# A change to a kernel

A Trainium2 kernel in Tile for eight cores.

## The inputs

From the reference program:

~~~python
kernel_name = 'mk_prb_d2_jaxref_r8_2739e7'
~~~

The reference program's inputs, by name, type and shape, before any split over the cores:

~~~text
L0_attn_hidden_states: bfloat16 [4, 512, 256]
L0_attn_w_qkv: bfloat16 [768, 256]
L0_attn_b_qkv: bfloat16 [768]
L0_attn_w_out: bfloat16 [256, 256]
L0_attn_b_out: bfloat16 [256]
L0_ffn_gate_weight: bfloat16 [16, 256]
L0_ffn_w_gate: bfloat16 [16, 256, 176]
L0_ffn_w_up: bfloat16 [16, 256, 176]
L0_ffn_w_down: bfloat16 [16, 176, 256]
L0_ffn_ws_gate: bfloat16 [256, 352]
L0_ffn_ws_up: bfloat16 [256, 352]
L0_ffn_ws_down: bfloat16 [352, 256]
L1_attn_w_qkv: bfloat16 [384, 256]
L1_attn_b_qkv: bfloat16 [384]
L1_attn_w_out: bfloat16 [256, 256]
L1_attn_b_out: bfloat16 [256]
L1_ffn_W1: bfloat16 [7, 256, 256]
L1_ffn_Wg: bfloat16 [7, 256, 256]
L1_ffn_W2: bfloat16 [7, 256, 256]
L1_ffn_Ws1: bfloat16 [256, 256]
L1_ffn_Wsg: bfloat16 [256, 256]
L1_ffn_Ws2: bfloat16 [256, 256]
L1_ffn_gate_w: bfloat16 [256, 7]
L1_ffn_gate_b: bfloat16 [7]
L1_ffn_biases: bfloat16 [7]
~~~

## The kernel

This version passes the check below. Parts that the changes do not touch are left out, as marked.

~~~python
from contextlib import ExitStack
import concourse.bass as bass
from concourse import mybir
from concourse.libnrt import (
    PhysicalAddress,
    get_dma_mask_from_physical,
    logical_to_physical_core_id,
)
F32 = mybir.dt.float32
BF16 = mybir.dt.bfloat16
U8 = mybir.dt.uint8
F16 = mybir.dt.float16
ALU = mybir.AluOpType
ACTF = mybir.ActivationFunctionType
AX = mybir.AxisListType
ET = mybir.EngineType
GROUPS = [list(range(8))]
EPS = 1e-5
OFF = 64.0
def input_shard_spec():
    return {"L0_attn_hidden_states": (("core_a", "core_b"), None, None)}
def _route(arm, rank):
    phys = logical_to_physical_core_id(arm.logical - arm.logical % 8 + rank)
    pa = PhysicalAddress.from_phys(phys)
    return pa, get_dma_mask_from_physical(arm.pa.phys, phys)
def kernel(tc, ins, outs):
    with ExitStack() as es:
        _build(tc, ins, outs, es)
def _build(tc, ins, outs, es):
    nc = tc.nc
# ... lines 31 to 37 stand in the diff
        return ps.tile(shape, dt, name="pt", tag="t", bufs=1)
    def psum_m(shape, dt=F32):
        return ps.tile(shape, dt, name="pm", tag="m", bufs=1)
    def psum_b(shape, dt=F32):
        return ps.tile(shape, dt, name="pb", tag="accb", bufs=1)
    def psum_s(shape, dt=F32):
        return ps.tile(shape, dt, name="pss", tag="s", bufs=2)
    mm = nc.tensor.matmul
    peer0 = st([128, 2, 128], F16, "peer0")
    peer1 = st([128, 2, 128], F16, "peer1")
    gat = st([128, 7, 2, 256], BF16, "gat")
    cc = es.enter_context(tc.collective(replica_groups=GROUPS, shared_outs=[peer0[:], peer1[:], gat[:]], sems=3))
    recv0, recv1, rv = cc.sems
    dr = es.enter_context(tc.tile_pool(name="dr", bufs=1, space=bass.MemoryType.DRAM))
    V, S, G, T = nc.vector, nc.scalar, nc.gpsimd, nc.tensor
    half = nc.sync.partition_id() % 2
    x_in = ins["L0_attn_hidden_states"]
    xa = st([128, 4, 256], BF16, "xa")
    for i, off in ((0, half * 256), (1, 256 - half * 256)):
        nc.sync.dma_start(
            out=xa[:, 2 * i : 2 * i + 2, :],
            in_=x_in[0, bass.ds(off, 256), :].rearrange("(t p) h -> p t h", p=128),
        )
    wq0 = st([128, 6, 256], BF16, "wq0")
    S.dma_start(out=wq0[:], in_=ins["L0_attn_w_qkv"].rearrange("(c p) h -> p c h", p=128))
    b0row = st([128, 128], BF16, "b0row")
    V.memset(b0row[:], 0.0)
    S.dma_start(out=b0row[0:6, :], in_=ins["L0_attn_b_qkv"].rearrange("(c p) -> c p", p=128))
    wsg = st([128, 2, 352], BF16, "wsg")
    wsu = st([128, 2, 352], BF16, "wsu")
    wsd = st([128, 3, 256], BF16, "wsd")
    nc.sync.dma_start(out=wsg[:], in_=ins["L0_ffn_ws_gate"].rearrange("(k p) f -> p k f", p=128))
    nc.sync.dma_start(out=wsu[:], in_=ins["L0_ffn_ws_up"].rearrange("(k p) f -> p k f", p=128))
    gw0 = st([16, 256], BF16, "gw0")
    nc.sync.dma_start(out=gw0[:], in_=ins["L0_ffn_gate_weight"][:, :])
    wo0 = st([128, 2, 256], BF16, "wo0")
    nc.sync.dma_start(out=wo0[:], in_=ins["L0_attn_w_out"].rearrange("(c p) h -> p c h", p=128))
    bo0 = st([128, 256], BF16, "bo0")
    nc.sync.dma_start(out=bo0[:], in_=ins["L0_attn_b_out"][:].partition_broadcast(128))
    wg = st([128, 2, 16, 176], BF16, "wg")
    wu = st([128, 2, 16, 176], BF16, "wu")
    wd = st([128, 22, 256], BF16, "wd")
# ... lines 80 to 82 left out
    for i in range(4):
        e0, e1 = eb[i : i + 2]
        for dst, name in ((wg, "L0_ffn_w_gate"), (wu, "L0_ffn_w_up")):
            for k in range(2):
                nc.sync.dma_start(
                    out=dst[:, k, e0:e1, :],
                    in_=ins[name][e0:e1, 128 * k : 128 * k + 128, :].rearrange("e p f -> p e f"),
                )
        if i == 0:
            nc.sync.dma_start(
                out=wsd[:, 0:2, :], in_=ins["L0_ffn_ws_down"][0:256, :].rearrange("(c p) h -> p c h", p=128)
            )
            nc.sync.dma_start(out=wsd[0:96, 2, :], in_=ins["L0_ffn_ws_down"][256:352, :])
        c0, c1 = cb[i : i + 2]
        nc.sync.dma_start(out=wd[:, c0:c1, :], in_=wd_v[:, c0:c1, :])
# ... lines 98 to 100 left out
    w1o = st([128, 2, 256], BF16, "w1o")
    nc.sync.dma_start(out=w1o[:], in_=ins["L1_attn_w_out"].rearrange("(c p) h -> p c h", p=128))
# ... lines 103 to 105 left out
    bo1 = st([128, 256], BF16, "bo1")
    bv1 = st([128, 64], BF16, "bv1")
    gb1 = st([128, 7], BF16, "gb1")
    bs1 = st([128, 7], BF16, "bs1")
# ... lines 110 to 117 left out
    nc.sync.dma_start(out=gb1[:], in_=ins["L1_ffn_gate_b"][:].partition_broadcast(128))
    nc.sync.dma_start(out=bs1[:], in_=ins["L1_ffn_biases"][:].partition_broadcast(128))
    nc.sync.dma_start(out=bv1[:], in_=b1[320:384].partition_broadcast(128))
    W1 = st([128, 8, 2, 256], BF16, "W1")
    Wg = st([128, 8, 2, 256], BF16, "Wg")
    W2 = st([128, 8, 2, 256], BF16, "W2")
    for dst, name in ((W1, "L1_ffn_Ws1"), (Wg, "L1_ffn_Wsg"), (W2, "L1_ffn_Ws2")):
        nc.sync.dma_start(out=dst[:, 7, :, :], in_=ins[name].rearrange("(k p) f -> p k f", p=128))
    for dst, name in ((W1, "L1_ffn_W1"), (Wg, "L1_ffn_Wg"), (W2, "L1_ffn_W2")):
        nc.sync.dma_start(out=dst[:, 0:7, :, :], in_=ins[name].rearrange("e (k p) f -> p e k f", p=128))
    nc.sync.dma_start(out=bo1[:], in_=ins["L1_attn_b_out"][:].partition_broadcast(128))
    id32 = st([128, 128], F32, "id32")
    id16 = st([128, 128], F16, "id16")
    idb = st([128, 128], BF16, "idb")
    idm = st([128, 128], BF16, "idm")
    for t, v in ((id16, 1.0), (idb, 1.0), (id32, 1.0), (idm, 1.0 / 64)):
        G.memset(t[:], 0.0)
        G.affine_select(
            out=t[:], in_=t[:], compare_op=ALU.not_equal, fill=v, base=0, pattern=[[-1, 128]], channel_multiplier=1
        )
# ... lines 138 to 144 stand in the diff
    V.memset(Wz1[:], 0.0)
    sel = st([128, 2816], F16, "sel")
    for lo, hi in ((0, 768), (768, 1792), (1792, 2816)):
        v = sel[:, lo:hi]
        G.memset(v, 1.0)
        G.affine_select(
            out=v, in_=v, compare_op=ALU.is_ge, fill=0.0, base=lo, pattern=[[1, hi - lo]], channel_multiplier=-176
        )
        G.affine_select(
            out=v, in_=v, compare_op=ALU.is_ge, fill=0.0, base=175 - lo, pattern=[[-1, hi - lo]],
            channel_multiplier=176,
        )
    ones8 = st([128, 128], BF16, "ones8")
    V.memset(ones8[:], 0.0)
    V.memset(ones8[:].rearrange("p (r e) -> p r e", r=4)[:, :, 0:8], 1.0)
    bd = st([128, 4, 32], BF16, "bd")
    bdsel = st([128, 4, 32], BF16, "bdsel")
    G.memset(bdsel[:], 0.0)
    for r in range(4):
        G.memset(bdsel[32 * r : 32 * r + 1, r, :], 1.0)
    offc = st([128, 1], F32, "offc")
    mpad = [st([128, 4, 128], BF16, f"mpad{i}") for i in range(2)]
    for t in mpad:
        G.memset(t[:], 0.0)
    wqp = st([128, 2, 8, 128], BF16, "wqp")
    G.memset(wqp[:], 0.0)
    wkp = st([128, 2, 2, 128], BF16, "wkp")
# ... lines 172 to 189 stand in the diff
    xnT32 = st([128, 2, 256], F32, "xnT32")
    A = st([128, 2, 256], F16, "A")
    woT = st([128, 2, 256], BF16, "woT")
    M0 = st([128, 2, 256], F16, "M0")
    kb = st([128, 2], F32, "kb")
    rb0 = st([128, 256], F32, "rb0")
    b0c = st([128, 6], BF16, "b0c")
# ... lines 197 to 358 stand in the diff
        for t in range(2):
            G.tensor_tensor(xr[:, t, :], xa[:, t, :], rb0[:], ALU.add)
    PT0 = st([128, 4, 256], F16, "PT0")
    ctxT0 = st([128, 2, 256], F16, "ctxT0")
    def pt_trans(qt):
# ... lines 364 to 382 stand in the diff
    w1oT = st([128, 2, 256], BF16, "w1oT")
    gw1f = st([128, 2, 7], F32, "gw1f")
    def prep_q():
        pt = psum_t([128, 2, 3, 128], BF16)
        for k in range(2):
            for oc in range(3):
                T.transpose(pt[:, k, oc, :], w1q[:, oc, 128 * k : 128 * k + 128], idb[:])
        for k in range(2):
            for a in range(2):
                S.copy(
                    wqp[:, k, 4 * a : 4 * a + 4, :].rearrange("p j (r e) -> p j r e", r=4)[:, :, :, 0:8],
                    pt[:, k, a, :].rearrange("p (r j d) -> p j r d", r=4, j=4),
                )
            S.copy(
                wkp[:, k, :, :].rearrange("p a (r e) -> p a r e", r=4)[:, :, :, 0:8],
                pt[:, k, 2, 0:64].rearrange("p (a r d) -> p a r d", a=2, r=4),
            )
        S.copy(wv1[:], pt[:, :, 2, 64:128])
    def prep_b():
        pt = psum_t([128, 10])
        mm(pt[:], brow[:].rearrange("p r e -> p (r e)"), idb[:, 0:10], start=True, stop=True)
        V.tensor_copy(bq1[:], pt[:, 0:8])
# ... lines 405 to 438 stand in the diff
    yT = st([128, 2, 2, 128], F16, "yT")
# ... lines 440 to 457 stand in the diff
        dst = qT[:, a, :, 128 * t : 128 * t + 128]
        if eng is V:
            V.tensor_tensor(dst, pq[:], bq1[:, 4 * a : 4 * a + 4].unsqueeze(2).to_broadcast([128, 4, 128]), ALU.add)
# ... lines 461 to 479 stand in the diff
    nm = st([128, 2, 256], F32, "nm")
# ... lines 481 to 521 stand in the diff
    s1 = st([128, 2], F32, "s1")
    pr1 = st([128, 2, 7], F32, "pr1")
    bp1 = st([128, 2, 8], F32, "bp1")
    mx1 = st([128, 2, 8], F32, "mx1")
# ... lines 526 to 562 stand in the diff
        wdr = dr.tile([8, 256], BF16, name="wdr")
        nc.sync.dma_start(out=wdr[:], in_=WT1[:])
        nc.sync.dma_start(
# ... lines 566 to 592 stand in the diff
        V.scalar_tensor_tensor(qv, pt[:], offc[:, 0:1], qv, ALU.add, ALU.add)
    PTs = {}
    def st_mm(s, kt):
        u, rp = divmod(s, 2)
        qt, a = units[u]
        if kt == 0:
            PTs[s] = wk.tile([128, 4, 2, 4, 128], BF16, name="PT", tag="PT", bufs=2)
        p = psum_s([128, 2, 512])
        for ri in range(2):
            r = 2 * rp + ri
# ... lines 603 to 608 stand in the diff
        pt = psum_t([128, 2, 4, 9])
        for ri in range(2):
            for j in range(4):
# ... lines 612 to 669 stand in the diff
    for arm in tc.SwitchCoreId([ET.Pool, ET.SP], n=128):
        r = arm.logical % 8
        if r == 0:
            cc.wait_entry_barrier(synchronizes=[gat[:]])
            nc.sync.dma_start(out=ov[:, 0, :, :], in_=xo[:])
            n = 0
            for o in range(1, 8):
                src = logical_to_physical_core_id(arm.logical + o)
                n += bin(get_dma_mask_from_physical(src, arm.pa.phys)).count("1")
            cc.wait_inc(rv, n, acquire=[gat[:]])
            nc.sync.dma_start(out=ov[:, 1:8, :, :], in_=gat[:])
        else:
            pa_, mask = _route(arm, 0)
            cc.remote_dma(gat[:, r - 1, :, :], xo[:], remote_sem=rv, pid=pa_.pnc, routing_id=pa_.rid, dma_engine_mask=mask)
~~~

## The check

Each version is built for the chip and then run in the instruction-level simulator with its race detector on. The run must end, and the outputs must be finite and agree with the reference within bounds. A version can fail by a data race, a semaphore race, a deadlock, NaN or inf, wrong values, a read of memory that it has not written, or a refusal by the build. The simulator fills memory that was never written with NaN and refuses most reads of bytes that still belong to an earlier tile. Tile gives a tile its slot at its first write; tiles of one tag take their slots in the order in which the code first writes them, while other ready work may be reordered; a deadlock over slots is found when the kernel is built.

## Change 1, to the kernel above

~~~diff
--- before.py
+++ after.py
@@ -31,7 +31,7 @@
     cst = es.enter_context(tc.sbuf_pool(name="cst", bufs=1))
     wk = es.enter_context(tc.sbuf_pool(name="wk", bufs=2))
     ps = es.enter_context(tc.psum_pool(name="ps", bufs=1))
-    es.enter_context(tc.manual_schedule(engines={ET.PE}))
+    es.enter_context(tc.manual_schedule(engines={ET.PE, ET.DVE, ET.Activation}))
     def st(shape, dt, name):
         return cst.tile(shape, dt, name=name, tag=name)
     def psum_t(shape, dt=F32):
@@ -138,7 +138,6 @@
     epst = st([128, 1], F32, "epst")
     V.memset(epst[:], EPS)
     col8 = st([128, 1], F32, "col8")
-    V.tensor_reduce(col8[:], id32[:, 8::32], AX.X, ALU.add)
     Wz = st([128, 2, 128], F16, "Wz")
     V.memset(Wz[:], 0.0)
     Wz1 = st([128, 2, 128], BF16, "Wz1")
@@ -172,18 +171,12 @@
     G.memset(wkp[:], 0.0)
     vp = st([128, 4, 8, 9], BF16, "vp")
     G.memset(vp[:], 1.0)
-    def ln_stats(src, tiles, tag):
-        n = len(tiles)
-        stt = wk.tile([128, n, 6], F32, name="stt", tag=tag + "st")
-        mv = wk.tile([128, n, 2], F32, name="mv", tag=tag + "mv")
-        for i, t in enumerate(tiles):
-            V.bn_stats(stt[:, i, :], src[:, t, :])
-        for i in range(n):
-            V.bn_aggr(mv[:, i, :], stt[:, i, :])
-        rs = wk.tile([128, n], F32, name="rs", tag=tag + "rs")
+    def bn(src, t, stt, i):
+        V.bn_stats(stt[:, i, :], src[:, t, :])
+    def rstd(rs, mv):
         S.activation(rs[:], mv[:, :, 1], ACTF.Sqrt, bias=epst[:])
-        V.reciprocal(rs[:], rs[:])
-        return mv, rs
+    def norm_to(dst, src, mv, rs, t, i):
+        V.tensor_scalar(dst[:, t, :], src[:, t, :], mv[:, i, 0:1], rs[:, i : i + 1], ALU.subtract, ALU.mult)
     xn = st([128, 4, 256], F16, "xn")
     xn32 = st([128, 2, 256], F32, "xn32")
     xnT = st([128, 2, 512], F16, "xnT")
@@ -197,162 +190,119 @@
     gT0 = st([128, 2, 16], F32, "gT0")
     tmpT = st([128, 2, 256], F16, "tmpT")
     xr = st([128, 2, 256], F32, "xr")
+    stt = [st([128, 2, 6], F32, f"stt{i}") for i in range(2)]
+    mv = [st([128, 2, 2], F32, f"mv{i}") for i in range(2)]
+    rs = [st([128, 2], F32, f"rs{i}") for i in range(2)]
+    nmr = st([128, 2], F32, "nmr")
     pa = psum_m([128, 2, 256])
     for h1 in range(2):
         for o in range(2):
             mm(pa[:, h1, :], wq0[:, o, 128 * h1 : 128 * h1 + 128], wq0[:, 2 + o, :], start=o == 0, stop=o == 1)
-    stats = []
-    for hv in range(2):
-        mv, rs = ln_stats(xa, [2 * hv, 2 * hv + 1], f"l0{hv}")
-        for t in range(2):
-            V.tensor_scalar(
-                xn[:, 2 * hv + t, :], xa[:, 2 * hv + t, :], mv[:, t, 0:1], rs[:, t : t + 1], ALU.subtract, ALU.mult
-            )
-        stats.append((mv, rs))
-    S.activation(A[:], pa[:], ACTF.Copy, scale=1.0 / 16)
-    pt = psum_t([128, 6])
-    mm(pt[:], b0row[:], idb[:, 0:6], start=True, stop=True)
-    V.tensor_copy(b0c[:], pt[:])
+    pb0 = psum_b([128, 6])
+    mm(pb0[:], b0row[:], idb[:, 0:6], start=True, stop=True)
+    bn(xa, 0, stt[0], 0)
+    bn(xa, 1, stt[0], 1)
+    V.bn_aggr(mv[0][:, 0, :], stt[0][:, 0, :])
+    V.bn_aggr(mv[0][:, 1, :], stt[0][:, 1, :])
+    rstd(rs[0], mv[0])
+    V.tensor_reduce(col8[:], id32[:, 8::32], AX.X, ALU.add)
+    bn(xa, 2, stt[1], 0)
+    S.copy(A[:], pa[:])
+    V.reciprocal(rs[0][:], rs[0][:])
+    norm_to(xn, xa, mv[0], rs[0], 0, 0)
+    norm_to(xn, xa, mv[0], rs[0], 1, 1)
+    V.scalar_tensor_tensor(nmr[:], mv[0][:, :, 0], -1.0, rs[0][:], ALU.mult, ALU.mult)
+    V.tensor_copy(b0c[:], pb0[:])
+    for t in range(2):
+        S.activation(xn32[:, t, :], xa[:, t, :], ACTF.Identity, bias=nmr[:, t : t + 1], scale=rs[0][:, t : t + 1])
+    bn(xa, 3, stt[1], 1)
+    V.bn_aggr(mv[1][:, 0, :], stt[1][:, 0, :])
+    V.bn_aggr(mv[1][:, 1, :], stt[1][:, 1, :])
+    rstd(rs[1], mv[1])
     def x_transposes(hv):
         pt = psum_t([128, 2, 2, 128], F16)
         for t in range(2):
             for k in range(2):
                 T.transpose(pt[:, k, t, :], xn[:, 2 * hv + t, 128 * k : 128 * k + 128], id16[:])
         V.tensor_copy(xnT[:, :, 256 * hv : 256 * hv + 256], pt[:].rearrange("p k t c -> p k (t c)"))
-    def transpose2(dst, src):
-        pt = psum_t([128, 2, 2, 128], BF16)
+    def transpose2(dst, src, psum, cp):
+        pt = psum([128, 2, 2, 128], BF16)
         for oc in range(2):
             for k in range(2):
                 T.transpose(pt[:, k, oc, :], src[:, oc, 128 * k : 128 * k + 128], idb[:])
-        S.copy(dst[:], pt[:].rearrange("p k o c -> p k (o c)"))
+        cp(dst[:], pt[:].rearrange("p k o c -> p k (o c)"))
     x_transposes(0)
-    pb = psum_t([128, 2])
+    pkb = psum_b([128, 2])
     for h2 in range(2):
         for o in range(2):
-            mm(pb[:, h2 : h2 + 1], wq0[:, 2 + o, 128 * h2 : 128 * h2 + 128], b0c[:, o : o + 1], start=o == 0, stop=o == 1)
-    V.tensor_scalar(kb[:], pb[:], 1.0 / 16, None, ALU.mult)
-    pt = psum_m([128, 2, 256])
+            mm(pkb[:, h2 : h2 + 1], wq0[:, 2 + o, 128 * h2 : 128 * h2 + 128], b0c[:, o : o + 1], start=o == 0, stop=o == 1)
+    V.tensor_scalar(kb[:], pkb[:], 1.0 / 16, None, ALU.mult)
+    ptm = psum_m([128, 2, 256])
     for h2 in range(2):
         for h1 in range(2):
-            mm(pt[:, h2, :], A[:, h1, 128 * h2 : 128 * h2 + 128], xnT[:, h1, 0:256], start=h1 == 0, stop=h1 == 1)
+            mm(ptm[:, h2, :], A[:, h1, 128 * h2 : 128 * h2 + 128], xnT[:, h1, 0:256], start=h1 == 0, stop=h1 == 1)
+    V.reciprocal(rs[1][:], rs[1][:])
+    norm_to(xn, xa, mv[1], rs[1], 2, 0)
+    norm_to(xn, xa, mv[1], rs[1], 3, 1)
     for h2 in range(2):
-        V.tensor_scalar(tmpT[:, h2, :], pt[:, h2, :], kb[:, h2 : h2 + 1], None, ALU.add)
+        V.tensor_scalar(tmpT[:, h2, :], ptm[:, h2, :], 1.0 / 16, kb[:, h2 : h2 + 1], ALU.mult, ALU.add)
     x_transposes(1)
-    def moe_up(wgate, wup, cols, rhs, dt, tag, bufs):
-        s = psum_s([128, 2, 2, 256])
-        for which, w in ((0, wgate), (1, wup)):
-            for ci, (c, n) in enumerate(cols):
-                for k in range(2):
-                    mm(s[0:n, which, ci, :], w(k, c, n), rhs(k), start=k == 0, stop=k == 1)
-        nn = len(cols)
-        n = cols[0][1]
-        sl = wk.tile([128, 2, 256], dt, name="sl", tag=tag + "sl", bufs=3)
-        t = wk.tile([128, 2, 256], dt, name="tt", tag=tag + "tt", bufs=bufs)
-        S.activation(sl[0:n, 0:nn, :], s[0:n, 0, 0:nn, :], ACTF.Silu)
-        V.tensor_tensor(t[0:n, 0:nn, :], s[0:n, 1, 0:nn, :], sl[0:n, 0:nn, :], ALU.mult)
-        return t
-    wgf = wg[:].rearrange("p k e f -> p k (e f)")
-    wuf = wu[:].rearrange("p k e f -> p k (e f)")
-    acc0 = [
-        ps.tile([128, 256], F32, name="acc00", tag="acc", bufs=1),
-        ps.tile([128, 256], F32, name="acc01", tag="accb", bufs=1),
-    ]
-    st0 = [False, False]
-    WT0 = st([128, 256], F16, "WT0")
-    rhs0 = lambda k: xnT[:, k, 0:256]
-    tts = {}
-    def up0(i):
-        if i < 2:
-            cols = [(0, 128), (128, 128)] if i == 0 else [(256, 96)]
-            tts[i] = moe_up(
-                lambda k, c, n: wsg[:, k, c : c + n], lambda k, c, n: wsu[:, k, c : c + n], cols, rhs0, F16, "e0", 8
-            )
-        else:
-            c = 256 * (i - 2)
-            tts[i] = moe_up(
-                lambda k, c, n: wgf[:, k, c : c + n], lambda k, c, n: wuf[:, k, c : c + n],
-                [(c, 128), (c + 128, 128)], rhs0, F16, "e0", 8,
-            )
-    def wb0(i):
-        if i < 2:
-            return
-        wb = psum_m([128, 2, 256])
-        for ci in range(2):
-            c = 256 * (i - 2) + 128 * ci
-            mm(wb[:, ci, :], sel[:, c : c + 128], WT0[:], start=True, stop=True)
-        a = wk.tile([128, 2, 256], F16, name="aa", tag="e0aa", bufs=12)
-        V.tensor_tensor(a[:], wb[:], tts[i][:], ALU.mult)
-        tts[i] = a
-    def down0(i, qt, last=False):
-        if i == 0:
-            ch = [(wsd[:, 0, :], 128), (wsd[:, 1, :], 128)]
-        elif i == 1:
-            ch = [(wsd[0:96, 2, :], 96)]
-        else:
-            ch = [(wd[:, 2 * i - 4, :], 128), (wd[:, 2 * i - 3, :], 128)]
-        for ci, (w, n) in enumerate(ch):
-            mm(acc0[qt][:], tts[i][0:n, ci, 128 * qt : 128 * qt + 128], w,
-               start=not st0[qt], stop=last and ci == len(ch) - 1, skip_group_check=True)
-            st0[qt] = True
-    up0(0)
+    pg = psum_b([128, 2, 16], BF16)
+    for k in range(2):
+        T.transpose(pg[:, k, :], gw0[:, 128 * k : 128 * k + 128], idb[0:16, 0:16])
+    V.tensor_copy(gT0[:], pg[:])
+    p32 = psum_m([128, 2, 2, 128], F32)
+    for t in range(2):
+        for k in range(2):
+            T.transpose(p32[:, k, t, :], xn32[:, t, 128 * k : 128 * k + 128], id32[:])
+    S.copy(xnT32[:], p32[:].rearrange("p k t c -> p k (t c)"))
     P0 = st([128, 2, 512], F16, "P0")
     nm0 = st([128, 2], F32, "nm0")
     sm0 = st([128, 2], F32, "sm0")
-    psc = psum_s([128, 2, 512])
+    psc = [psum_b([128, 512]), psum_t([128, 512])]
     for qt in range(2):
         for k in range(2):
-            mm(psc[:, qt, :], tmpT[:, k, 128 * qt : 128 * qt + 128], xnT[:, k, :], start=k == 0, stop=k == 1)
-        V.tensor_reduce(nm0[:, qt : qt + 1], psc[:, qt, :], AX.X, ALU.max, negate=True)
-        S.activation(P0[:, qt, :], psc[:, qt, :], ACTF.Exp, bias=nm0[:, qt : qt + 1], accum_out=sm0[:, qt : qt + 1])
-        V.reciprocal(sm0[:, qt : qt + 1], sm0[:, qt : qt + 1])
+            mm(psc[qt][:], tmpT[:, k, 128 * qt : 128 * qt + 128], xnT[:, k, :], start=k == 0, stop=k == 1)
+    for qt in range(2):
+        V.tensor_reduce(nm0[:, qt : qt + 1], psc[qt][:], AX.X, ALU.max, negate=True)
+        S.activation(P0[:, qt, :], psc[qt][:], ACTF.Exp, bias=nm0[:, qt : qt + 1], accum_out=sm0[:, qt : qt + 1])
+    plg = psum_m([128, 2, 16])
+    for qt in range(2):
+        for k in range(2):
+            mm(plg[:, qt, :], xnT32[:, k, 128 * qt : 128 * qt + 128], gT0[:, k, :], start=k == 0, stop=k == 1)
+    lg0 = st([128, 2, 16], F32, "lg0")
+    mx0 = st([128, 2, 8], F32, "mx0")
+    ng0 = st([128, 2], F32, "ng0")
+    sg0 = st([128, 2], F32, "sg0")
+    ex0 = st([128, 2, 16], F32, "ex0")
+    Wt0 = st([128, 2, 16], F32, "Wt0")
+    WT0 = st([128, 256], F16, "WT0")
+    V.tensor_copy(lg0[:], plg[:])
+    for qt in range(2):
+        V.max(mx0[:, qt, :], lg0[:, qt, :])
+    V.tensor_scalar(ng0[:], mx0[:, :, 0], -1.0, None, ALU.mult)
+    for qt in range(2):
+        S.activation(ex0[:, qt, :], lg0[:, qt, :], ACTF.Exp, bias=ng0[:, qt : qt + 1], accum_out=sg0[:, qt : qt + 1])
+    V.reciprocal(sm0[:], sm0[:])
+    for qt in range(2):
         V.tensor_scalar(P0[:, qt, :], P0[:, qt, :], sm0[:, qt : qt + 1], None, ALU.mult)
-    for t in range(2):
-        mv, rs = stats[0]
-        V.tensor_scalar(xn32[:, t, :], xa[:, t, :], mv[:, t, 0:1], rs[:, t : t + 1], ALU.subtract, ALU.mult)
-    def gate_t():
-        pg = psum_t([128, 2, 16], BF16)
-        for k in range(2):
-            T.transpose(pg[:, k, :], gw0[:, 128 * k : 128 * k + 128], idb[0:16, 0:16])
-        V.tensor_copy(gT0[:], pg[:])
-        pt = psum_m([128, 2, 2, 128], F32)
-        for t in range(2):
-            for k in range(2):
-                T.transpose(pt[:, k, t, :], xn32[:, t, 128 * k : 128 * k + 128], id32[:])
-        S.copy(xnT32[:], pt[:].rearrange("p k t c -> p k (t c)"))
-    def gate_l():
-        plg = psum_t([128, 2, 16])
-        for qt in range(2):
-            for k in range(2):
-                mm(plg[:, qt, :], xnT32[:, k, 128 * qt : 128 * qt + 128], gT0[:, k, :], start=k == 0, stop=k == 1)
-        lg0 = st([128, 2, 16], F32, "lg0")
-        V.tensor_copy(lg0[:], plg[:])
-        mx0 = st([128, 2, 8], F32, "mx0")
-        ng0 = st([128, 2], F32, "ng0")
-        sg0 = st([128, 2], F32, "sg0")
-        ex0 = st([128, 2, 16], F32, "ex0")
-        Wt0 = st([128, 2, 16], F32, "Wt0")
-        for qt in range(2):
-            V.max(mx0[:, qt, :], lg0[:, qt, :])
-        V.tensor_scalar(ng0[:], mx0[:, :, 0], -1.0, None, ALU.mult)
-        for qt in range(2):
-            S.activation(ex0[:, qt, :], lg0[:, qt, :], ACTF.Exp, bias=ng0[:, qt : qt + 1], accum_out=sg0[:, qt : qt + 1])
-        V.reciprocal(sg0[:], sg0[:])
-        for qt in range(2):
-            V.scalar_tensor_tensor(Wt0[:, qt, :], lg0[:, qt, :], mx0[:, qt, 3:4], ex0[:, qt, :], ALU.is_ge, ALU.mult)
-            V.tensor_scalar(Wz[:, qt, 0:16], Wt0[:, qt, :], sg0[:, qt : qt + 1], None, ALU.mult)
+    V.reciprocal(sg0[:], sg0[:])
+    for qt in range(2):
+        V.scalar_tensor_tensor(Wt0[:, qt, :], lg0[:, qt, :], mx0[:, qt, 3:4], ex0[:, qt, :], ALU.is_ge, ALU.mult)
+        V.tensor_scalar(Wz[:, qt, 0:16], Wt0[:, qt, :], sg0[:, qt : qt + 1], None, ALU.mult)
     def gate_w():
         pt = psum_t([128, 2, 128])
         for qt in range(2):
             mm(pt[:, qt, :], Wz[:, qt, :], id16[:], start=True, stop=True)
         V.tensor_copy(WT0[:], pt[:].rearrange("p q c -> p (q c)"))
     def m0_mm():
-        pm_ = psum_m([128, 2, 256])
+        pm_ = psum_t([128, 2, 256])
         for h1 in range(2):
             for o in range(2):
                 mm(pm_[:, h1, :], wq0[:, 4 + o, 128 * h1 : 128 * h1 + 128], woT[:, o, :], start=o == 0, stop=o == 1)
         S.copy(M0[:], pm_[:])
     def rb_mm():
-        pb = psum_m([128, 256])
+        pb = psum_t([128, 256])
         for o in range(2):
             mm(pb[:], b0c[:, 4 + o : 5 + o].to_broadcast([128, 128]), woT[:, o, :], start=o == 0, stop=o == 1)
         V.tensor_tensor(rb0[:], pb[:], bo0[:], ALU.add)
@@ -364,19 +314,71 @@
         pt = psum_t([128, 4, 128], F16)
         for kt in range(4):
             T.transpose(pt[:, kt, :], P0[:, qt, 128 * kt : 128 * kt + 128], id16[:])
-        V.tensor_copy(PT0[:, :, 128 * qt : 128 * qt + 128], pt[:])
+        S.copy(PT0[:, :, 128 * qt : 128 * qt + 128], pt[:])
     def ctx_mm():
         pt = psum_t([128, 2, 256])
         for h in range(2):
             for kt in range(4):
                 mm(pt[:, h, :], xn[:, kt, 128 * h : 128 * h + 128], PT0[:, kt, :], start=kt == 0, stop=kt == 3)
         S.copy(ctxT0[:], pt[:])
+    def up_mm(s, wgate, wup, cols, rhs, tok):
+        for which, w in ((0, wgate), (1, wup)):
+            for ci, (c, n) in enumerate(cols):
+                for k in range(2):
+                    mm(s[0:n, which, ci, tok], w(k, c, n), rhs(k), start=k == 0, stop=k == 1)
+    wgf = wg[:].rearrange("p k e f -> p k (e f)")
+    wuf = wu[:].rearrange("p k e f -> p k (e f)")
+    acc0 = [None, None]
+    st0 = [False, False]
+    pairs = {}
+    def acc_of(qt):
+        if acc0[qt] is None:
+            acc0[qt] = ps.tile([128, 256], F32, name=f"acc0{qt}", tag=("acc", "accb")[qt], bufs=1)
+        return acc0[qt]
     def att_out():
         for qt in range(2):
             for h in range(2):
-                mm(acc0[qt][:], ctxT0[:, h, 128 * qt : 128 * qt + 128], M0[:, h, :],
+                mm(acc_of(qt)[:], ctxT0[:, h, 128 * qt : 128 * qt + 128], M0[:, h, :],
                    start=not st0[qt], stop=False, skip_group_check=True)
                 st0[qt] = True
+    def up0(i):
+        s = psum_s([128, 2, 2, 256])
+        if i < 2:
+            cols = [(0, 128), (128, 128)] if i == 0 else [(256, 96)]
+            wa, wb_ = (lambda k, c, n: wsg[:, k, c : c + n]), (lambda k, c, n: wsu[:, k, c : c + n])
+        else:
+            c = 256 * (i - 2)
+            cols = [(c, 128), (c + 128, 128)]
+            wa, wb_ = (lambda k, c, n: wgf[:, k, c : c + n]), (lambda k, c, n: wuf[:, k, c : c + n])
+        up_mm(s, wa, wb_, cols, lambda k: xnT[:, k, 0:256], slice(0, 256))
+        n, nn = cols[0][1], len(cols)
+        sl = wk.tile([128, 2, 256], F16, name="sl", tag="e0sl", bufs=3)
+        S.activation(sl[0:n, 0:nn, :], s[0:n, 0, 0:nn, :], ACTF.Silu)
+        pairs[i] = (s, sl, n, nn)
+    def t0(i):
+        s, sl, n, nn = pairs[i]
+        t = wk.tile([128, 2, 256], F16, name="tt", tag="e0tt", bufs=4)
+        V.tensor_tensor(t[0:n, 0:nn, :], s[0:n, 1, 0:nn, :], sl[0:n, 0:nn, :], ALU.mult)
+        pairs[i] = t
+    def wb0(i):
+        wb = psum_m([128, 2, 256])
+        for ci in range(2):
+            c = 256 * (i - 2) + 128 * ci
+            mm(wb[:, ci, :], sel[:, c : c + 128], WT0[:], start=True, stop=True)
+        a = wk.tile([128, 2, 256], F16, name="aa", tag="e0aa", bufs=11)
+        V.tensor_tensor(a[:], wb[:], pairs[i][:], ALU.mult)
+        pairs[i] = a
+    def down0(i, qt, last=False):
+        if i == 0:
+            ch = [(wsd[:, 0, :], 128), (wsd[:, 1, :], 128)]
+        elif i == 1:
+            ch = [(wsd[0:96, 2, :], 96)]
+        else:
+            ch = [(wd[:, 2 * i - 4, :], 128), (wd[:, 2 * i - 3, :], 128)]
+        for ci, (w, n) in enumerate(ch):
+            mm(acc_of(qt)[:], pairs[i][0:n, ci, 128 * qt : 128 * qt + 128], w,
+               start=not st0[qt], stop=last and ci == len(ch) - 1, skip_group_check=True)
+            st0[qt] = True
     wv1 = st([128, 2, 64], BF16, "wv1")
     bq1 = st([128, 8], F32, "bq1")
     bk1 = st([128, 2], F32, "bk1")
@@ -405,34 +407,43 @@
         V.scalar_tensor_tensor(bk1[:], col8[:].to_broadcast([128, 2]), 64.0, pt[:, 8:10], ALU.mult, ALU.add)
         V.tensor_copy(gw1f[:], gw1[:])
         V.tensor_scalar(offc[:], col8[:], -OFF * 8.0 ** 0.5 / 64, None, ALU.mult)
+        G.tensor_scalar(W2[:, 7, :, :], W2[:, 7, :, :], 0.5, None, ALU.mult)
+    def prep_bd():
         pt = psum_t([128, 128])
         mm(pt[:], ones8[:], bdsel[:].rearrange("p r e -> p (r e)"), start=True, stop=True)
         V.tensor_copy(bd[:].rearrange("p r e -> p (r e)"), pt[:])
+    NP = 13
+    HOLD = 6
     extra = {
-        1: [gate_t],
-        2: [lambda: transpose2(woT, wo0)],
-        3: [gate_l, lambda: pt_trans(0)],
-        4: [m0_mm, lambda: pt_trans(1)],
-        5: [gate_w, ctx_mm],
-        6: [rb_mm, lambda: wb0(2)],
-        7: [att_out, lambda: wb0(3), lambda: down0(0, 0), lambda: down0(1, 0), lambda: down0(2, 0)],
-        8: [lambda: wb0(4), lambda: wb0(5), lambda: down0(0, 1), lambda: down0(1, 1), lambda: down0(3, 0)],
-        9: [lambda: wb0(6), lambda: wb0(7), lambda: down0(4, 0), lambda: down0(5, 0), lambda: prep_q()],
-        10: [lambda: wb0(8), lambda: wb0(9), lambda: down0(6, 0), lambda: down0(7, 0)],
-        11: [lambda: wb0(10), lambda: down0(8, 0), lambda: down0(9, 0), prep_b, lambda: transpose2(w1oT, w1o)],
-        12: [lambda: wb0(11), lambda: down0(10, 0), lambda: down0(2, 1), lambda: down0(3, 1)],
+        0: [lambda: transpose2(woT, wo0, psum_m, S.copy)],
+        1: [gate_w],
+        2: [lambda: pt_trans(0)],
+        3: [lambda: pt_trans(1)],
+        4: [m0_mm],
+        5: [ctx_mm],
+        6: [rb_mm],
+        7: [att_out],
+        8: [prep_q],
+        9: [prep_b],
+        10: [prep_bd],
+        11: [lambda: transpose2(w1oT, w1o, psum_t, S.copy)],
     }
-    NP = 13
-    for i in range(1, NP):
+    for i in range(NP):
         up0(i)
         for f in extra.get(i, []):
             f()
-    wb0(12)
-    down0(11, 0)
-    down0(4, 1)
-    down0(12, 0, last=True)
-    for i in range(5, NP):
-        down0(i, 1, last=i == NP - 1)
+        if i - 1 >= 2:
+            wb0(i - 1)
+        t0(i)
+        if i - 2 >= 0:
+            down0(i - 2, 0)
+            if i - 2 < HOLD:
+                down0(i - 2, 1)
+    down0(NP - 2, 0)
+    wb0(NP - 1)
+    for i in range(HOLD, HOLD + 3):
+        down0(i, 1)
+    down0(NP - 1, 0, last=True)
     x1 = st([128, 2, 256], F32, "x1")
     y32 = st([128, 2, 256], F32, "y32")
     yT32 = st([128, 2, 2, 128], F32, "yT32")
@@ -440,18 +451,27 @@
     qT = st([128, 2, 4, 256], F16, "qT")
     kT = st([128, 2, 512], F16, "kT")
     SC = 8.0 ** -0.5
-    def norm1(t):
+    def x1_stats(t):
         V.tensor_tensor(x1[:, t, :], acc0[t][:], xr[:, t, :], ALU.add)
-        mv, rs = ln_stats(x1, [t], f"l1{t}")
-        V.tensor_scalar(y32[:, t, :], x1[:, t, :], mv[:, 0, 0:1], rs[:, 0:1], ALU.subtract, ALU.mult)
+        bn(x1, t, stt[0], t)
+        V.bn_aggr(mv[0][:, t, :], stt[0][:, t, :])
+        S.activation(rs[1][:, t : t + 1], mv[0][:, t, 1:2], ACTF.Sqrt, bias=epst[:])
+    def y_norm(t):
+        V.reciprocal(rs[1][:, t : t + 1], rs[1][:, t : t + 1])
+        V.tensor_scalar(y32[:, t, :], x1[:, t, :], mv[0][:, t, 0:1], rs[1][:, t : t + 1], ALU.subtract, ALU.mult)
+        G.tensor_tensor(x1[:, t, :], x1[:, t, :], bo1[:], ALU.add)
+    def y_trans(t):
         pt = psum_m([128, 2, 128], F32)
         for k in range(2):
             T.transpose(pt[:, k, :], y32[:, t, 128 * k : 128 * k + 128], id32[:])
         V.tensor_copy(yT[:, t, :, :], pt[:])
         S.copy(yT32[:, t, :, :], pt[:])
-        G.tensor_tensor(x1[:, t, :], x1[:, t, :], bo1[:], ALU.add)
-    def q_proj(t, a, eng):
-        pq = psum_m([128, 4, 128])
+    def send(t, dst, sem):
+        for arm in tc.SwitchCoreId([ET.Pool], n=128):
+            pa_, mask = _route(arm, (arm.logical % 8) ^ 1)
+            cc.remote_dma(dst[:], yT[:, t, :, :], remote_sem=sem, pid=pa_.pnc, routing_id=pa_.rid, dma_engine_mask=mask)
+    def q_proj(t, a, psum, eng):
+        pq = psum([128, 4, 128])
         for j in range(4):
             for k in range(2):
                 mm(pq[:, j, :], wqp[:, k, 4 * a + j, :], yT[:, t, k, :], start=k == 0, stop=k == 1)
@@ -461,19 +481,23 @@
         else:
             for j in range(4):
                 S.activation(dst[:, j, :], pq[:, j, :], ACTF.Identity, bias=bq1[:, 4 * a + j : 4 * a + j + 1])
-    def kv_proj(src, blk):
-        pk = psum_t([128, 2, 128])
+    def kv_mm(src, psum):
+        p = psum([128, 320])
         for a in range(2):
             for k in range(2):
-                mm(pk[:, a, :], wkp[:, k, a, :], src[:, k, :], start=k == 0, stop=k == 1)
+                mm(p[:, 128 * a : 128 * a + 128], wkp[:, k, a, :], src[:, k, :], start=k == 0, stop=k == 1)
+        for k in range(2):
+            mm(p[:, 256:320], src[:, k, :], wv1[:, k, :], start=k == 0, stop=k == 1)
+        return p
+    def k_ev(p, blk):
         V.tensor_tensor(
-            kT[:, :, 128 * blk : 128 * blk + 128], pk[:], bk1[:].unsqueeze(2).to_broadcast([128, 2, 128]), ALU.add
+            kT[:, :, 128 * blk : 128 * blk + 128], p[:, 0:256].rearrange("p (a c) -> p a c", a=2),
+            bk1[:].unsqueeze(2).to_broadcast([128, 2, 128]), ALU.add,
         )
-        pv = psum_m([128, 64])
-        for k in range(2):
-            mm(pv[:], src[:, k, :], wv1[:, k, :], start=k == 0, stop=k == 1)
+    def v_ev(p, blk):
         V.tensor_tensor(
-            vp[:, blk, :, 0:8], pv[:].rearrange("p (g d) -> p g d", g=8), bv1[:].rearrange("p (g d) -> p g d", g=8), ALU.add
+            vp[:, blk, :, 0:8], p[:, 256:320].rearrange("p (g d) -> p g d", g=8),
+            bv1[:].rearrange("p (g d) -> p g d", g=8), ALU.add,
         )
     sq = st([128, 2, 512], BF16, "sq")
     n2 = st([128, 2, 256], F32, "n2")
@@ -481,41 +505,11 @@
     mk = st([128, 2, 256], U8, "mk")
     ks = st([128, 2, 256], F16, "ks")
     bdm = bd[:].rearrange("p r e -> p (r e)")
-    def norms(hv):
-        pn = psum_b([128, 2, 256])
+    def norms(hv, psum):
+        pn = psum([128, 2, 256])
         for a in range(2):
             mm(pn[:, a, :], bdm, sq[:, a, 256 * hv : 256 * hv + 256], start=True, stop=True)
         return pn
-    def select_own():
-        G.tensor_tensor(sq[:, :, 0:256], kT[:, :, 0:256], kT[:, :, 0:256], ALU.mult)
-        pn = norms(0)
-        S.copy(n2[:], pn[:])
-    def select_peer():
-        V.tensor_tensor(sq[:, :, 256:512], kT[:, :, 256:512], kT[:, :, 256:512], ALU.mult)
-        S.copy(ks[:], kT[:, :, 256:512])
-        pn = norms(1)
-        V.tensor_tensor(mk[:], n2[:], pn[:], ALU.is_ge)
-        V.tensor_tensor(nm[:], n2[:], pn[:], ALU.max)
-        V.copy_predicated(ks[:], mk[:], kT[:, :, 0:256])
-        V.tensor_tensor(mk[:, :, 0:128], nm[:, :, 128:256], nm[:, :, 0:128], ALU.is_ge)
-        V.copy_predicated(ks[:, :, 0:128], mk[:, :, 0:128], ks[:, :, 128:256])
-    def send(t, dst, sem):
-        for arm in tc.SwitchCoreId([ET.Pool], n=128):
-            pa_, mask = _route(arm, (arm.logical % 8) ^ 1)
-            cc.remote_dma(dst[:], yT[:, t, :, :], remote_sem=sem, pid=pa_.pnc, routing_id=pa_.rid, dma_engine_mask=mask)
-    norm1(0)
-    send(0, peer0, recv0)
-    q_proj(0, 0, V)
-    kv_proj(yT[:, 0, :, :], 0)
-    norm1(1)
-    send(1, peer1, recv1)
-    cc.wait_inc(recv0, 16, acquire=[peer0[:]])
-    cc.wait_inc(recv1, 16, acquire=[peer1[:]])
-    kv_proj(yT[:, 1, :, :], 1)
-    plg = psum_t([128, 2, 8])
-    for qt in range(2):
-        for k in range(2):
-            mm(plg[:, qt, 0:7], yT32[:, qt, k, :], gw1f[:, k, :], start=k == 0, stop=k == 1)
     lg1 = st([128, 2, 7], F32, "lg1")
     ex1 = st([128, 2, 7], F32, "ex1")
     ng1 = st([128, 2], F32, "ng1")
@@ -526,37 +520,64 @@
     w1s = st([128, 2], F32, "w1s")
     Wt1 = st([128, 2, 7], F32, "Wt1")
     G.memset(bp1[:], -1.0e30)
-    V.tensor_tensor(lg1[:], plg[:, :, 0:7], gb1[:].unsqueeze(1).to_broadcast([128, 2, 7]), ALU.add)
-    V.tensor_reduce(ng1[:], lg1[:], AX.X, ALU.max, negate=True)
-    for qt in range(2):
-        S.activation(ex1[:, qt, :], lg1[:, qt, :], ACTF.Exp, bias=ng1[:, qt : qt + 1], accum_out=s1[:, qt : qt + 1])
-    V.reciprocal(s1[:], s1[:])
-    for qt in range(2):
-        V.tensor_scalar(pr1[:, qt, :], ex1[:, qt, :], s1[:, qt : qt + 1], None, ALU.mult)
-    V.tensor_tensor(bp1[:, :, 0:7], pr1[:], bs1[:].unsqueeze(1).to_broadcast([128, 2, 7]), ALU.add)
-    for qt in range(2):
-        V.max(mx1[:, qt, :], bp1[:, qt, :])
-        V.scalar_tensor_tensor(
-            Wt1[:, qt, :], bp1[:, qt, 0:7], mx1[:, qt, 2:3], pr1[:, qt, :], ALU.is_ge, ALU.mult,
-            accum_out=w1s[:, qt : qt + 1],
-        )
-    V.reciprocal(w1s[:], w1s[:])
-    for qt in range(2):
-        V.tensor_scalar(Wz1[:, qt, 0:7], Wt1[:, qt, :], w1s[:, qt : qt + 1], None, ALU.mult)
-    acc1 = ps.tile([128, 2, 256], F32, name="acc1", tag="acc", bufs=1)
+    def gate1_a(psum):
+        plg = psum([128, 2, 8])
+        for qt in range(2):
+            for k in range(2):
+                mm(plg[:, qt, 0:7], yT32[:, qt, k, :], gw1f[:, k, :], start=k == 0, stop=k == 1)
+        V.tensor_tensor(lg1[:], plg[:, :, 0:7], gb1[:].unsqueeze(1).to_broadcast([128, 2, 7]), ALU.add)
+        V.tensor_reduce(ng1[:], lg1[:], AX.X, ALU.max, negate=True)
+        for qt in range(2):
+            S.activation(ex1[:, qt, :], lg1[:, qt, :], ACTF.Exp, bias=ng1[:, qt : qt + 1], accum_out=s1[:, qt : qt + 1])
+    def gate1_b():
+        V.reciprocal(s1[:], s1[:])
+        for qt in range(2):
+            V.tensor_scalar(pr1[:, qt, :], ex1[:, qt, :], s1[:, qt : qt + 1], None, ALU.mult)
+        V.tensor_tensor(bp1[:, :, 0:7], pr1[:], bs1[:].unsqueeze(1).to_broadcast([128, 2, 7]), ALU.add)
+        for qt in range(2):
+            V.max(mx1[:, qt, :], bp1[:, qt, :])
+            V.scalar_tensor_tensor(
+                Wt1[:, qt, :], bp1[:, qt, 0:7], mx1[:, qt, 2:3], pr1[:, qt, :], ALU.is_ge, ALU.mult,
+                accum_out=w1s[:, qt : qt + 1],
+            )
+        V.reciprocal(w1s[:], w1s[:])
+        for qt in range(2):
+            V.tensor_scalar(Wz1[:, qt, 0:7], Wt1[:, qt, :], w1s[:, qt : qt + 1], 0.5, ALU.mult, ALU.mult)
     started = [False]
+    accs = [None]
     ctx1 = st([128, 2, 256], F16, "ctx1")
-    t1s = {}
-    yrhs = lambda k: yT[:, :, k, :]
-    def up1(e):
-        t1s[e] = moe_up(
-            lambda k, c, n: W1[:, e, k, c : c + n], lambda k, c, n: Wg[:, e, k, c : c + n],
-            [(0, 128), (128, 128)], yrhs, BF16, "e1", 8,
-        )
+    tt1 = st([128, 8, 2, 256], BF16, "tt1")
+    ups = {}
     WT1 = st([8, 256], BF16, "WT1")
     WB1 = st([128, 7, 256], BF16, "WB1")
-    def wb1():
-        pt = psum_t([128, 2, 128])
+    def up1_mm(e, toks):
+        if e not in ups:
+            ups[e] = psum_s([128, 2, 2, 256])
+        for t in toks:
+            up_mm(
+                ups[e], lambda k, c, n: W1[:, e, k, c : c + n], lambda k, c, n: Wg[:, e, k, c : c + n],
+                [(0, 128), (128, 128)], (lambda k: yT[:, :, k, :]) if t is None else (lambda k: yT[:, t, k, :]),
+                slice(0, 256) if t is None else slice(128 * t, 128 * t + 128),
+            )
+    def act1(e):
+        s = ups[e]
+        th = wk.tile([128, 2, 256], F32, name="th", tag="e1th", bufs=2)
+        w = wk.tile([128, 2, 256], F32, name="w", tag="e1w", bufs=2)
+        S.activation(th[:], s[:, 0, :, :], ACTF.Tanh, scale=0.5)
+        V.scalar_tensor_tensor(w[:], th[:], 1.0, s[:, 0, :, :], ALU.add, ALU.mult)
+        V.tensor_tensor(tt1[:, e, :, :], s[:, 1, :, :], w[:], ALU.mult)
+    def half1(e, ci):
+        s = psum_m([128, 2, 256])
+        for which, wt in ((0, W1), (1, Wg)):
+            for k in range(2):
+                mm(s[:, which, :], wt[:, e, k, 128 * ci : 128 * ci + 128], yT[:, :, k, :], start=k == 0, stop=k == 1)
+        th = wk.tile([128, 256], F32, name="thh", tag="e1thh", bufs=2)
+        w = wk.tile([128, 256], F32, name="wh", tag="e1wh", bufs=2)
+        S.activation(th[:], s[:, 0, :], ACTF.Tanh, scale=0.5)
+        V.scalar_tensor_tensor(w[:], th[:], 1.0, s[:, 0, :], ALU.add, ALU.mult)
+        V.tensor_tensor(tt1[:, e, ci, :], s[:, 1, :], w[:], ALU.mult)
+    def wb1(psum):
+        pt = psum([128, 2, 128])
         for qt in range(2):
             mm(pt[:, qt, :], Wz1[:, qt, :], idb[:], start=True, stop=True)
         V.tensor_copy(WT1[:], pt[0:8, :, :].rearrange("p q c -> p (q c)"))
@@ -566,27 +587,33 @@
             out=WB1[:].rearrange("p e t -> p (e t)"),
             in_=wdr[0:7, :].rearrange("e t -> (e t)").partition_broadcast(128),
         )
+    a1s = {}
     def mul1(e):
+        if e == 7:
+            a1s[e] = tt1[:, 7, :, :]
+            return
         a = wk.tile([128, 2, 256], BF16, name="a1", tag="e1aa", bufs=7)
-        G.tensor_tensor(a[:], t1s[e][:], WB1[:, e, :].unsqueeze(1).to_broadcast([128, 2, 256]), ALU.mult)
-        t1s[e] = a
-    def down1(e):
+        G.tensor_tensor(a[:], tt1[:, e, :, :], WB1[:, e, :].unsqueeze(1).to_broadcast([128, 2, 256]), ALU.mult)
+        a1s[e] = a[:]
+    def down1(e, last=False):
+        if accs[0] is None:
+            accs[0] = ps.tile([128, 2, 256], F32, name="acc1", tag="acc", bufs=1)
         for ci in range(2):
             for qt in range(2):
-                mm(acc1[:, qt, :], t1s[e][:, ci, 128 * qt : 128 * qt + 128], W2[:, e, ci, :],
-                   start=not started[0], stop=False, skip_group_check=True)
+                mm(accs[0][:, qt, :], a1s[e][:, ci, 128 * qt : 128 * qt + 128], W2[:, e, ci, :],
+                   start=not started[0], stop=last and ci == 1 and qt == 1, skip_group_check=True)
                 started[0] = True
     units = [(0, 0), (0, 1), (1, 0), (1, 1)]
-    def max_part(u, r):
+    def max_part(u, r, psum):
         qt, a = units[u]
-        p = (psum_m if r % 2 else psum_b)([128, 4, 128])
+        p = psum([128, 4, 128])
         for j in range(4):
             mm(p[:, j, :], qT[32 * r : 32 * r + 9, a, j, 128 * qt : 128 * qt + 128],
                ks[32 * r : 32 * r + 9, a, 0:128], start=True, stop=True)
         V.tensor_reduce(mpad[u % 2][:, :, 32 * r + 8], p[:], AX.X, ALU.max, negate=True)
-    def max_add(u):
+    def max_add(u, psum):
         qt, a = units[u]
-        pt = psum_t([128, 4, 128])
+        pt = psum([128, 4, 128])
         for j in range(4):
             mm(pt[:, j, :], mpad[u % 2][:, j, :], idm[:], start=True, stop=True)
         qv = qT[:, a, :, 128 * qt : 128 * qt + 128]
@@ -603,6 +630,7 @@
             mm(p[:, ri, :], kT[32 * r : 32 * r + 9, a, 128 * kt : 128 * kt + 128],
                qT[32 * r : 32 * r + 9, a, :, 128 * qt : 128 * qt + 128], start=True, stop=True)
         S.activation(PTs[s][:, kt, :, :, :], p[:].rearrange("p r (j q) -> p r j q", j=4), ACTF.Exp, scale=SC)
+    rcs = st([128, 8, 2, 4], F32, "rcs")
     def av_mm(s):
         u, rp = divmod(s, 2)
         qt, a = units[u]
@@ -612,58 +640,113 @@
                 for kt in range(4):
                     mm(pt[:, ri, j, :], PTs[s][:, kt, ri, j, :], vp[:, kt, 4 * a + 2 * rp + ri, :],
                        start=kt == 0, stop=kt == 3)
-        rc = wk.tile([128, 2, 4], F32, name="rc", tag="rc")
-        V.reciprocal(rc[:], pt[:, :, :, 8])
+        rc = rcs[:, s, :, :]
+        V.reciprocal(rc, pt[:, :, :, 8])
         g0 = 4 * a + 2 * rp
         dst = ctx1[:, qt, 32 * g0 : 32 * g0 + 64].rearrange("p (r j d) -> p r j d", r=2, j=4)
-        V.tensor_tensor(dst, pt[:, :, :, 0:8], rc[:].unsqueeze(3).to_broadcast([128, 2, 4, 8]), ALU.mult)
+        V.tensor_tensor(dst, pt[:, :, :, 0:8], rc.unsqueeze(3).to_broadcast([128, 2, 4, 8]), ALU.mult)
     xo = st([128, 2, 256], BF16, "xo")
     ctxT = st([128, 2, 2, 128], F16, "ctxT")
+    def moe_add():
+        for qt in range(2):
+            V.tensor_tensor(x1[:, qt, :], accs[0][:, qt, :], x1[:, qt, :], ALU.add)
     def out_proj(qt):
         pt = psum_t([128, 2, 128], F16)
         for k in range(2):
             T.transpose(pt[:, k, :], ctx1[:, qt, 128 * k : 128 * k + 128], id16[:])
         V.tensor_copy(ctxT[:, qt, :, :], pt[:])
-        for k in range(2):
-            mm(acc1[:, qt, :], ctxT[:, qt, k, :], w1oT[:, k, :], start=False, stop=k == 1, skip_group_check=True)
-        V.tensor_tensor(xo[:, qt, :], acc1[:, qt, :], x1[:, qt, :], ALU.add)
-    up1(7)
-    q_proj(0, 1, S)
-    select_own()
-    up1(0)
-    wb1()
-    kv_proj(peer0, 2)
-    kv_proj(peer1, 3)
-    up1(1)
-    select_peer()
-    q_proj(1, 0, V)
-    q_proj(1, 1, S)
-    up1(2)
-    for j in range(4):
-        max_part(0, j)
-    up1(3)
-    max_add(0)
-    up1(4)
-    up1(5)
-    up1(6)
-    for e in range(7):
+        po = psum_b([128, 256])
+        for k in range(2):
+            mm(po[:], ctxT[:, qt, k, :], w1oT[:, k, :], start=k == 0, stop=k == 1)
+        V.tensor_tensor(xo[:, qt, :], po[:], x1[:, qt, :], ALU.add)
+    x1_stats(0)
+    y_norm(0)
+    for i in range(HOLD + 3, NP):
+        down0(i, 1, last=i == NP - 1)
+    y_trans(0)
+    x1_stats(1)
+    send(0, peer0, recv0)
+    q_proj(0, 0, psum_t, S)
+    up1_mm(7, [0])
+    y_norm(1)
+    y_trans(1)
+    send(1, peer1, recv1)
+    pk0 = kv_mm(yT[:, 0, :, :], psum_b)
+    k_ev(pk0, 0)
+    v_ev(pk0, 0)
+    up1_mm(7, [1])
+    pk1 = kv_mm(yT[:, 1, :, :], psum_t)
+    k_ev(pk1, 1)
+    G.tensor_tensor(sq[:, :, 0:256], kT[:, :, 0:256], kT[:, :, 0:256], ALU.mult)
+    v_ev(pk1, 1)
+    gate1_a(psum_m)
+    act1(7)
+    cc.wait_inc(recv0, 16, acquire=[peer0[:]])
+    cc.wait_inc(recv1, 16, acquire=[peer1[:]])
+    up1_mm(0, [None])
+    q_proj(0, 1, psum_b, S)
+    gate1_b()
+    pn = norms(0, psum_t)
+    S.copy(n2[:], pn[:])
+    act1(0)
+    wb1(psum_m)
+    up1_mm(1, [None])
+    pk2 = kv_mm(peer0, psum_b)
+    pk3 = kv_mm(peer1, psum_t)
+    k_ev(pk2, 2)
+    k_ev(pk3, 3)
+    V.tensor_tensor(sq[:, :, 256:512], kT[:, :, 256:512], kT[:, :, 256:512], ALU.mult)
+    S.copy(ks[:], kT[:, :, 256:512])
+    pn = norms(1, psum_m)
+    V.tensor_tensor(mk[:], n2[:], pn[:], ALU.is_ge)
+    V.tensor_tensor(nm[:], n2[:], pn[:], ALU.max)
+    V.copy_predicated(ks[:], mk[:], kT[:, :, 0:256])
+    V.tensor_tensor(mk[:, :, 0:128], nm[:, :, 128:256], nm[:, :, 0:128], ALU.is_ge)
+    V.copy_predicated(ks[:, :, 0:128], mk[:, :, 0:128], ks[:, :, 128:256])
+    v_ev(pk2, 2)
+    v_ev(pk3, 3)
+    up1_mm(2, [None])
+    act1(1)
+    q_proj(1, 0, psum_t, S)
+    max_part(0, 0, psum_b)
+    max_part(0, 1, psum_m)
+    max_part(0, 2, psum_b)
+    max_part(0, 3, psum_m)
+    act1(2)
+    up1_mm(3, [None])
+    max_add(0, psum_t)
+    act1(3)
+    q_proj(1, 1, psum_b, S)
+    up1_mm(4, [None])
+    act1(4)
+    mul1(7)
+    for e in range(5):
         mul1(e)
-    downs = [7, 0, 1, 2, 3, 4, 5, 6]
+    fill = {
+        (0, 0): [lambda: max_part(1, 0, psum_b), lambda: max_part(1, 1, psum_b)],
+        (0, 1): [lambda: max_part(1, 2, psum_b), lambda: max_part(1, 3, psum_b)],
+        (1, 0): [lambda: max_add(1, psum_b), lambda: down1(7)],
+        (1, 1): [lambda: half1(5, 0), lambda: down1(0)],
+        (2, 0): [lambda: max_part(2, 0, psum_b), lambda: max_part(2, 1, psum_b), lambda: half1(5, 1), lambda: down1(1)],
+        (2, 1): [lambda: max_part(2, 2, psum_b), lambda: max_part(2, 3, psum_b), lambda: mul1(5), lambda: down1(2)],
+        (3, 0): [lambda: max_add(2, psum_b), lambda: half1(6, 0), lambda: down1(3)],
+        (3, 1): [lambda: half1(6, 1), lambda: mul1(6), lambda: down1(4)],
+        (4, 0): [lambda: max_part(3, 0, psum_b), lambda: max_part(3, 1, psum_b), lambda: down1(5)],
+        (4, 1): [lambda: max_part(3, 2, psum_b), lambda: max_part(3, 3, psum_b), lambda: down1(6, last=True)],
+        (5, 0): [lambda: max_add(3, psum_b), moe_add],
+        (5, 1): [lambda: out_proj(0)],
+    }
     for s in range(8):
-        u, rp = divmod(s, 2)
-        for kt in range(4):
-            st_mm(s, kt)
-            if rp == 0 and u < 3:
-                max_part(u + 1, kt)
-        if s >= 1 and s <= 4:
-            down1(downs[2 * s - 2])
-            down1(downs[2 * s - 1])
+        st_mm(s, 0)
+        st_mm(s, 1)
         if s >= 1:
             av_mm(s - 1)
-        if rp == 0 and u < 3:
-            max_add(u + 1)
-        if s == 4:
-            out_proj(0)
+        st_mm(s, 2)
+        for f in fill.get((s, 0), []):
+            f()
+        st_mm(s, 3)
+        for f in fill.get((s, 1), []):
+            f()
     av_mm(7)
     out_proj(1)
     ov = outs[0].rearrange("b s h -> (b s) h").rearrange("(r t p) h -> p r t h", t=2, p=128)
~~~

### Trace

1. Hunks in order.
- `manual_schedule` now fixes code order on PE, DVE and ACT.
- The `col8` reduce moves down.
- `ln_stats` becomes `bn`, `rstd` and `norm_to`, with constant tiles `stt`, `mv`, `rs`, `nmr`.
- Layer 0 attention and gate run before the expert loop. The 1/16 moves from `A` to `tmpT`, and scores use `accb` and `t` instead of `s`.
- `moe_up` splits into `up0` and `t0`. `e0tt` goes 8 to 4, `e0aa` 12 to 11, and `acc0` becomes lazy.
- The loop over `NP` is rewritten with `HOLD`.
- Layer 1 helpers take a PSUM tag. Silu becomes Tanh with factor 0.5. `tt1`, `half1`, `rcs` and `moe_add` are new, and `out_proj` gets its own PSUM tile.
- The attention loop takes a `fill` table.

2. With three engines in code order, a cycle needs a tile whose first write precedes, in code, the last read of the tile before it in its slot. Layer 0 prologue:
- Tag m: `pa` (read by `S.copy(A...)`), `ptm` (two `tmpT` writes), `p32` (`S.copy(xnT32...)`), `plg` (`lg0`), then `transpose2(woT...)`.
- Tag accb: `pb0` (`b0c`), `pkb` (`kb`), `pg` (`gT0`), `psc[0]` (reduce and Exp), then `acc0[1]`.
- Tag t: `x_transposes(0)`, `x_transposes(1)`, `psc[1]`, `gate_w`.

Each reader stands before the next writer. ACT's order is sqrt, `A`, two `xn32`, sqrt; `nmr`, read by the `xn32` pair, comes from DVE work that needs only the first sqrt. No loop of waits.

3. Expert loop by hand.
- i=0: `up0(0)` takes s slot 0; woT goes through m; `t0(0)`.
- i=1: s slot 1; `gate_w` writes WT0; `t0(1)`.
- i=2: slot 0 again, and its last reader `t0(0)` has passed. `pt_trans(0)`, `t0(2)`, `down0(0,0)`, `down0(0,1)`. The latter opens accb, whose `psc[0]` was read by Exp.
- i=3: `wb0(2)` reads `pairs[2]`, a plain tile by then, and WT0. Then `t0(3)`, `down0(1,*)`.
- i=4: `t0(4)` takes the tt slot of pair 0, last read in i=2.
- i=5 reuses pair 1's slot, read in i=3. i=6 reuses pair 2's, read by `wb0(2)` in i=3.
- i=12: `wb0(11)`, `t0(12)`, `down0(10,0)`.

The tail does `down0(11,0)`, `wb0(12)`, qt 1 for 6..8, `down0(12,0)`, later 9..12. With `i - 2 < HOLD` covering 0..5, qt 1 gets 0..12 once each. The `aa` tiles number 11, for 2..12, equal to bufs=11, so holding them blocks nothing.

4. Could the accumulators be restarted? `start=not st0[qt]` is true only on the first matmul of each; `att_out` at i=7 finds both flags set. acc0 and acc1 occupy separate tags, so one start does not clear the other's bits. The Trainium skill, PSUM page, says a start clears bits over the whole bank; the groups of `up_mm` sharing a bank run one after another, each finished before the next start, so no partial sum is lost. This includes `up1_mm(7, [0])` and `[1]`, which write disjoint tokens.

5. Dependencies of the extras: `m0_mm` (4) needs woT (0). `ctx_mm` (5) needs PT0 (2, 3). `att_out` needs M0 and ctxT0. `prep_q` (8), `prep_b` (9), `prep_bd` (10) precede layer 1. `col8` is reduced before `prep_b` uses it. Lines filling `brow` and `w1q` are left out; the change does not print new writers of them.

6. Arithmetic. `tmpT` = (A·x)/16 + kb, with kb = pkb/16: the old value. `nmr` = -mean·rs, so Identity gives (x-mean)·rs. The new `w` = (tanh(x/2)+1)·x is twice Silu. Routed experts get 0.5 in `Wz1`; the shared one gets it from `G.tensor_scalar(W2[:, 7, :, :]...)`, issued once in `prep_b` and read later by `down1(7)`. Is either doubled or missed? Index 7 bypasses WB1 in `mul1`, and 0..6 do not see the W2 scaling. Balanced.

7. Layer 1 slots.
- Tag t: `q_proj(0,0)`, pk1, norms(0), pk3, `q_proj(1,0)`, `max_add(0)`, then av and transposes.
- Tag accb: acc0[1] (read by `x1_stats(1)`), pk0, `q_proj(0,1)`, pk2, `max_part(0,0)` and `(0,2)`, `q_proj(1,1)`, then fills.
- Tag m: `y_trans` twice, `gate1_a`, `wb1`, norms(1), `max_part(0,1)` and `(0,3)`, then `half1`.

pk2 and pk3 stay held until `v_ev(pk2, 2)` and `v_ev(pk3, 3)`, and the next users, `max_part(0,0)` and `q_proj(1,0)`, come after. Tag s: ups 7, 0, 1, 2, 3, 4; e=1 follows `act1(7)`, e=2 follows `act1(0)`, e=3 follows `act1(1)`, e=4 follows `act1(2)`, and `st_mm(0,0)` follows `act1(3)`.

8. Attention loop. s=0: four `st_mm`, with `max_part(1,0..3)`. s=1: `av_mm(0)`, `max_add(1)` at (1,0), before `st_mm(2,0)` reads unit 1. Units 2 and 3 get `max_add` at (3,0) and (5,0), before s=4 and s=6. PT slots: PTs[2] reuses PTs[0], read by `av_mm(0)` at s=1; PTs[7] reuses PTs[5], read by `av_mm(5)` at s=6. `half1(5,1)` at (2,0) precedes `mul1(5)` at (2,1) and `down1(5)` at (4,0); `mul1(6)` at (3,1) precedes `down1(6)`. `moe_add` at (5,0) follows the last down. `out_proj(0)` at (5,1) needs av 0..3, the last issued at s=4.

9. Is a row-tile collision possible, since consecutive `max_part` calls now both use `psum_b`? The PSUM page names two row tiles writing one bank as an error. Here each call's tile is released only by its DVE reduce, so the next matmuls wait on that read and cannot overlap. `st_mm` puts its two row tiles in `p[:, ri, :]`, 2 KiB apart, hence different banks.

10. `accs[0]`: only the last qt=1 matmul carries stop, and `moe_add` reads qt=0 too. The PSUM page says `last_mm` has no observable effect, and `skip_group_check=True` is set. The read follows the writes through the tile dependency.

11. Operands. `act1` multiplies one PSUM input by one SBUF input each time. GpSimd touches only SBUF (W2, x1, sq, tt1). PSUM totals stay 1+1+1+1+4 = 8 banks. SBUF gains about 20 KiB (tt1 8, e1th and e1w 8, halves 4, rcs) and drops 16 KiB (tt 4, aa 1, e1sl 3, e1tt 8): small growth.

12. Peer exchange: sends go out before `cc.wait_inc`, both waits acquire peer0 and peer1, and pk2 and pk3 come later. Counts stay 16 and the semaphores unchanged. Which engine performs the wait is not printed; nothing ahead of it depends on the peer data.

13. Forecast: the riskiest new access is the pk2/pk3 hold across the selection block under fixed order; `v_ev(pk2, 2)` and `v_ev(pk3, 3)`, placed before the next users of accb and t, close it. No fault remains on the printed lines, so a pass is expected, with a slot deadlock as the leading alternative.

Verdict before the run: it passes the check (chance of passing: 82 in 100).

### Result

The version was refused by the build.

~~~text
ValueError: Not enough space for pool "wk" with 53 kb per partition, max_allocated=0 in MemoryType.SB. There was 52.59375 kb per partition left
Pool allocated at kernel.py:42
~~~

## Trying a fix

The build stops on SBUF space: pool wk asks for 53 KiB per partition and 52.59375 KiB is left, so 0.40625 KiB is missing. The printed wk tags add up to that request: e0sl 3, e0tt 4, e0aa 11, PT 16, e1th 4, e1w 4, e1thh 2, e1wh 2, e1aa 7. The change adds 12 KiB of F32 temporaries here and an 8 KiB constant, tt1, in cst. It also leaves e0aa at bufs=11, one slot for every expert tile 2..12. A repair has to free at least 416 bytes without blocking fixed order. e0aa has room: HOLD = 6 lets down0(i, 1) release tiles 2..5 inside the loop, so at most tiles 6..12, seven in all, are held together. Eight slots suffice, and no dtype changes.

~~~diff
--- before.py
+++ after.py
@@ -366,5 +366,5 @@
             c = 256 * (i - 2) + 128 * ci
             mm(wb[:, ci, :], sel[:, c : c + 128], WT0[:], start=True, stop=True)
-        a = wk.tile([128, 2, 256], F16, name="aa", tag="e0aa", bufs=11)
+        a = wk.tile([128, 2, 256], F16, name="aa", tag="e0aa", bufs=8)
         V.tensor_tensor(a[:], wb[:], pairs[i][:], ALU.mult)
         pairs[i] = a
~~~

With e0aa at 8 KiB, wk asks for 50 KiB against 52.59375 KiB left. The new risk is slot reuse: tiles 10, 11 and 12 follow tiles 2, 3 and 4, whose last reads, down0(2, 1) to down0(4, 1), stand at i=4 to 6, while the new writes come from i=11 onward. No wait cycle arises there. The refusal came before scheduling and simulation, so a deadlock or a value error elsewhere in this large change may still be hidden. Chance of passing: 80 in 100.

The patched version passed the check.

The run confirms that the pools fit with `e0aa` at eight slots; the patched version was not run on a chip. The patch cures the fault. It gives up three slots, so tiles 10 to 12 now wait for the reads of tiles 2 to 4. "It also leaves e0aa at bufs=11" is inexact: the change lowered it from 12. How few slots would do was not tested.

## Why change 1 failed

The rule comes from the message: pool `wk` must fit in what the pools before it leave per partition.

Before the change the large `wk` tags made 57 KiB, besides small statistics tiles and `rc`, and still fitted. The change lowered `wk` by between 4 and 5 KiB, but `cst` grew by more: besides `tt1`, `rcs` adds 256 bytes, and the `stt`, `mv`, `rs` and `nmr` tiles add 288 if each is padded to 32 bytes. The slack that had protected `wk` was smaller than the difference.

On a chip. The build refuses this version, so no program exists and nothing reaches a chip.

The trace in hindsight. Step 11 went wrong. It wrote "SBUF gains about 20 KiB" against "drops 16 KiB" and closed with "small growth". A net gain of about 4 KiB was assumed to fit, with no total formed. It also left `stt`, `mv`, `rs` and `nmr` out of the gain.

Step 1 overstates that layer 0 attention and gate run before the expert loop: `gate_w`, `pt_trans`, `m0_mm`, `ctx_mm`, `rb_mm` and `att_out` stand in `extra` and run inside it. This has no effect on the result.

Step 4 is also wrong, without effect on the result, that acc0 and acc1 occupy separate tags: `acc0[0]` and the layer 1 tile `acc1` both take tag `acc`. Nothing is lost there, because `x1_stats(0)`, the last reader of `acc0[0]`, stands before `down1(7)`, the first writer of `acc1`.

The total could nearly be formed. With 32-byte padding the printed `st` tiles sum to 157152 bytes. The uses of `w1q` imply another 1536, and those of `brow` (128 output partitions) likely 256. That is 158944 bytes, leaving 54048 of the 208 KiB that the SBUF skill page calls usable, against 54272 wanted by `wk`. The remaining 192 bytes to the message's figure likely lie in lines left out and in allocation details.

Step 12 left open which engine performs `cc.wait_inc`. By default none does; later accesses to the `acquire` buffers wait.

To carry over. When a change adds or enlarges SBUF tiles or moves them between pools, add up all SBUF pools in bytes against the usable SBUF per partition, even where the net growth is only about 4 KiB. Bound tiles whose declarations are unseen by the way they are indexed.
